# Split-precision feed-forward matmuls with a run-time weight check, and a rebalancing of the feed-forward work over the engines

A Trainium2 kernel in raw Bass, reviewed for correctness before it was run.

## The reference

~~~python
import numpy as np
import jax
import jax.numpy as jnp
def _softmax(x, axis=-1):
    return jax.nn.softmax(x, axis=axis)
def _gelu(x):
    return jax.nn.gelu(x, approximate=True)
def _silu(x):
    return jax.nn.silu(x)
def _sigmoid(x):
    return jax.nn.sigmoid(x)
def _layernorm(x, axis=-1, eps=1e-05):
    m = jnp.mean(x, axis=axis, keepdims=True)
    v = jnp.var(x, axis=axis, keepdims=True)
    return (x - m) / jnp.sqrt(v + eps)
def _scatter_add(tgt, idx, src, axis=0):
    return tgt.at[idx].add(src)
def _segment_sum(src, seg, n):
    return jax.ops.segment_sum(src, seg, n)
kernel_name = 'mk_xattn_ffn_d1_seqx_r8_c3c947'
def setup_inputs(seed: int=0):
    np.random.seed(seed)
    _w = jnp.asarray
    def _rec_inputs():
        import jax
        import jax.numpy as jnp
        _rk = jax.random.key(seed)
        x = 0.000341 + 1 * jax.random.normal(jax.random.fold_in(_rk, 1), (16, 128, 256), jnp.float32)
        _lenS = 128 - jax.random.randint(jax.random.fold_in(_rk, 7), (16,), 0, max(1, 128 // 4) + 1, jnp.int32)
        _lenS2 = 128 - jax.random.randint(jax.random.fold_in(_rk, 8), (16,), 0, max(1, 128 // 4) + 1, jnp.int32)
        _ctx_2048P = jax.random.normal(jax.random.fold_in(_rk, 11), (16, 16, 256), jnp.float32)
        _ctx_2048c = jax.random.dirichlet(jax.random.fold_in(_rk, 511), 0.3 * jnp.ones((16,), jnp.float32), (16, 128))
        _ctx_2048t = jnp.einsum('bsk,bkd->bsd', _ctx_2048c, _ctx_2048P)
        _ctx_2048t = _ctx_2048t * jax.lax.rsqrt(jnp.mean(jnp.square(_ctx_2048t)) + 1e-12) * 0.953939
        ctx_2048 = -1.47943e-05 + 1.00017 * (_ctx_2048t + 0.3 * jax.random.normal(jax.random.fold_in(_rk, 611), (16, 128, 256), jnp.float32))
        return (x, ctx_2048)
    x, ctx_2048 = _rec_inputs()
    def _L0_xattn_setup():
        import jax, jax.numpy as jnp
        import numpy as np
        def _wkv(time_decay, time_first, k, v):
            w = -jnp.exp(time_decay)
            u = time_first
            B, T, C = k.shape
            aa = jnp.zeros((B, C), dtype=k.dtype)
            bb = jnp.zeros((B, C), dtype=k.dtype)
            pp = jnp.full((B, C), -1e+38, dtype=k.dtype)
            def step(carry, kv_t):
                aa, bb, pp = carry
                kt, vt = kv_t
                ww = u + kt
                q = jnp.maximum(pp, ww)
                e1 = jnp.exp(pp - q)
                e2 = jnp.exp(ww - q)
                y_t = (e1 * aa + e2 * vt) / (e1 * bb + e2)
                ww2 = pp + w
                q2 = jnp.maximum(ww2, kt)
                e1b = jnp.exp(ww2 - q2)
                e2b = jnp.exp(kt - q2)
                new_carry = (e1b * aa + e2b * vt, e1b * bb + e2b, q2)
                return (new_carry, y_t)
            ks = jnp.transpose(k, (1, 0, 2))
            vs = jnp.transpose(v, (1, 0, 2))
            _, ys = jax.lax.scan(step, (aa, bb, pp), (ks, vs))
            return jnp.transpose(ys, (1, 0, 2))
        key = jax.random.key(seed)
        k1, k2, k3, k4 = jax.random.split(key, 4)
        B, T, C = (8, 128, 256)
        return {'batch_size': B, 'seq_len': T, 'embedding_dim': C, 'time_decay': jax.random.normal(k1, (C,), dtype=jnp.float32), 'time_first': jax.random.normal(k2, (C,), dtype=jnp.float32), 'k': jax.random.normal(k3, (B, T, C), dtype=jnp.float32), 'v': jax.random.normal(k4, (B, T, C), dtype=jnp.float32)}
    _L0_xattn_all = _L0_xattn_setup()
    _L0_xattn_in = {k: v for k, v in _L0_xattn_all.items() if k in ('time_decay', 'time_first')}
    del _L0_xattn_all
    def _L0_ffn_setup():
        import jax, jax.numpy as jnp
        import numpy as np
        D_MODEL = 256
        D_FF = 1024
        BATCH = 4
        SEQ = 256
        MAX_EXP = 4
        NUM_BITS = 8
        C_CHUNKS = 2
        SCALE = 0.1
        def _pow2_ternary(key, out_dim, in_dim, max_exp):
            k1, k2 = jax.random.split(key)
            t = jax.random.randint(k1, (out_dim, in_dim), -1, 2).astype(jnp.float32)
            e = jax.random.randint(k2, (out_dim, in_dim), 0, max_exp + 1).astype(jnp.float32)
            return t * jnp.exp2(-e)
        def _lookup_act(h):
            total_bits = NUM_BITS * C_CHUNKS
            qmax = 2 ** (total_bits - 1) - 1
            qmin = -2 ** (total_bits - 1)
            q = jnp.clip(jnp.round(h / SCALE), qmin, qmax)
            return jax.nn.gelu(q * SCALE)
        key = jax.random.key(seed)
        kx, k1, k2 = jax.random.split(key, 3)
        x = jax.random.normal(kx, (BATCH, SEQ, D_MODEL), dtype=jnp.float32)
        W1 = _pow2_ternary(k1, D_FF, D_MODEL, MAX_EXP)
        W2 = _pow2_ternary(k2, D_MODEL, D_FF, MAX_EXP)
        return {'x': x, 'W1': W1, 'W2': W2}
    _L0_ffn_all = _L0_ffn_setup()
    _L0_ffn_in = {k: v for k, v in _L0_ffn_all.items() if k in ('W1', 'W2')}
    del _L0_ffn_all
    return {'x': x, 'ctx_2048': ctx_2048, 'L0_xattn_time_decay': _L0_xattn_in['time_decay'], 'L0_xattn_time_first': _L0_xattn_in['time_first'], 'L0_ffn_W1': _L0_ffn_in['W1'], 'L0_ffn_W2': _L0_ffn_in['W2']}
def reference(x, ctx_2048, L0_xattn_time_decay, L0_xattn_time_first, L0_ffn_W1, L0_ffn_W2):
    import jax
    import jax.numpy as jnp
    def _L0_xattn_ref(batch_size, seq_len, embedding_dim, time_decay, time_first, k, v):
        import jax, jax.numpy as jnp
        import numpy as np
        def _wkv(time_decay, time_first, k, v):
            w = -jnp.exp(time_decay)
            u = time_first
            B, T, C = k.shape
            aa = jnp.zeros((B, C), dtype=k.dtype)
            bb = jnp.zeros((B, C), dtype=k.dtype)
            pp = jnp.full((B, C), -1e+38, dtype=k.dtype)
            def step(carry, kv_t):
                aa, bb, pp = carry
                kt, vt = kv_t
                ww = u + kt
                q = jnp.maximum(pp, ww)
                e1 = jnp.exp(pp - q)
                e2 = jnp.exp(ww - q)
                y_t = (e1 * aa + e2 * vt) / (e1 * bb + e2)
                ww2 = pp + w
                q2 = jnp.maximum(ww2, kt)
                e1b = jnp.exp(ww2 - q2)
                e2b = jnp.exp(kt - q2)
                new_carry = (e1b * aa + e2b * vt, e1b * bb + e2b, q2)
                return (new_carry, y_t)
            ks = jnp.transpose(k, (1, 0, 2))
            vs = jnp.transpose(v, (1, 0, 2))
            _, ys = jax.lax.scan(step, (aa, bb, pp), (ks, vs))
            return jnp.transpose(ys, (1, 0, 2))
        assert seq_len <= 128
        return _wkv(time_decay, time_first, k, v)
    def _L0_ffn_ref(x, W1, W2):
        import jax, jax.numpy as jnp
        import numpy as np
        D_MODEL = 256
        D_FF = 1024
        BATCH = 4
        SEQ = 256
        MAX_EXP = 4
        NUM_BITS = 8
        C_CHUNKS = 2
        SCALE = 0.1
        def _pow2_ternary(key, out_dim, in_dim, max_exp):
            k1, k2 = jax.random.split(key)
            t = jax.random.randint(k1, (out_dim, in_dim), -1, 2).astype(jnp.float32)
            e = jax.random.randint(k2, (out_dim, in_dim), 0, max_exp + 1).astype(jnp.float32)
            return t * jnp.exp2(-e)
        def _lookup_act(h):
            total_bits = NUM_BITS * C_CHUNKS
            qmax = 2 ** (total_bits - 1) - 1
            qmin = -2 ** (total_bits - 1)
            q = jnp.clip(jnp.round(h / SCALE), qmin, qmax)
            return jax.nn.gelu(q * SCALE)
        h = jnp.einsum('bsd,fd->bsf', x, W1)
        a = _lookup_act(h)
        return jnp.einsum('bsf,df->bsd', a, W2)
    x = x + _L0_xattn_ref(16, 128, 256, L0_xattn_time_decay, L0_xattn_time_first, _layernorm(x, axis=-1), ctx_2048)
    x = x + _L0_ffn_ref(_layernorm(x, axis=-1), L0_ffn_W1, L0_ffn_W2)
    return x
_drawn_inputs = setup_inputs
def setup_inputs(seed=0):
    import zlib
    import numpy as np
    out = dict(_drawn_inputs(seed))
    spreads = {}
    factors = {}
    for name, (base, spread) in spreads.items():
        noise = np.random.default_rng([zlib.crc32(name.encode()), seed]).standard_normal(out[name].shape)
        drawn = base * np.exp(spread * noise) if base else spread * noise
        out[name] = jnp.asarray(drawn.astype(out[name].dtype))
    for name, factor in factors.items():
        out[name] = (out[name] * factor).astype(out[name].dtype)
    return out
~~~

## The kernel before

This version passed the check below.

~~~python
from contextlib import ExitStack
import concourse.bass as bass
from concourse import mybir
P = 128
EPS = 1e-5
Q_SCALE = 0.1
Q_MAX = 32767.0
Q_MIN = -32768.0
ALU = mybir.AluOpType
ACT = mybir.ActivationFunctionType
F32 = mybir.dt.float32
I16 = mybir.dt.int16
def build_wkv_ffn(nc, x, ctx_v, time_decay, time_first, w1, w2, out):
    NB, T, C = x.shape
    F = w1.shape[0]
    CH = C // P
    FT = F // P
    GB = 4
    G = NB // GB
    GT = GB * T
    assert T == P and GT == 512 and CH == 2 and w2.shape == (C, F)
    A_BUF = 4
    Q_BUF = 3
    with ExitStack() as ctx:
        def sb(name, shape, dt=F32):
            return ctx.enter_context(nc.sbuf_tensor(name, shape, dt))
        def psum(name, shape):
            return ctx.enter_context(nc.psum_tensor(name, shape, F32))
        def sem(name):
            return ctx.enter_context(nc.semaphore(name))
        ident = sb("ident", [P, P])
        xs = sb("xs", [P, NB, C])
        vs = sb("vs", [P, NB, C])
        e_nat = sb("e_nat", [P, NB, C])
        ev_nat = sb("ev_nat", [P, NB, C])
        w1_nat = sb("w1_nat", [P, FT, C])
        w2_nat = sb("w2_nat", [P, CH, F])
        w1T = sb("w1T", [P, CH, F])
        w2T = sb("w2T", [P, FT, C])
        par = sb("par", [P, 2, CH])
        par_t = sb("par_t", [P, 3, CH])
        decay = sb("decay", [P, CH])
        em = sb("em", [P, CH])
        eu = sb("eu", [P, CH])
        keep = sb("keep", [P, 2 * GT])
        decay_row = sb("decay_row", [P, CH, 2 * GT])
        minus_half = sb("minus_half", [P, GB])
        st1 = sb("st1", [P, NB, 6])
        mv1 = sb("mv1", [P, NB, 2])
        ve1 = sb("ve1", [P, NB])
        rstd1 = sb("rstd1", [P, NB])
        nmr1 = sb("nmr1", [P, NB])
        st2 = sb("st2", [P, NB, 6])
        mv2 = sb("mv2", [P, NB, 2])
        ve2 = sb("ve2", [P, NB])
        rstd2 = sb("rstd2", [P, NB])
        state = sb("state", [P, CH, 2, GB, T])
        ee = sb("ee", [P, CH, 2, GB, T])
        numden = sb("numden", [P, 2, CH, GB, T])
        log_den = sb("log_den", [P, CH * GT])
        rden = sb("rden", [P, CH * GT])
        newton = sb("newton", [P, CH * GT])
        y_neg = sb("y_neg", [P, CH, GT])
        z = sb("z", [P, GB, C])
        zT = sb("zT", [P, 2, CH, GT])
        hq = sb("hq", [P, Q_BUF, GT], I16)
        act = sb("act", [P, A_BUF, GT])
        out_sb = sb("out_sb", [P, 2, GB, C])
        ps_wkv = psum("ps_wkv", [P, 2, GT])
        ps_yz = psum("ps_yz", [P, 2, GT])
        ps_h = psum("ps_h", [P, 2, GT])
        ps_o = psum("ps_o", [P, GB, C])
        x_in = [sem(f"x_in{g}") for g in range(G)]
        v_in = [sem(f"v_in{g}") for g in range(G)]
        par_in = sem("par_in")
        w1_in = sem("w1_in")
        w2_in = sem("w2_in")
        out_done = [sem(f"out_done{p}") for p in range(2)]
        consts_filled = sem("consts_filled")
        ident_ready = sem("ident_ready")
        par_steps = sem("par_steps")
        signs_ready = sem("signs_ready")
        coeffs_ready = sem("coeffs_ready")
        decay_ready = sem("decay_ready")
        stats1 = sem("stats1")
        aggr1 = sem("aggr1")
        var1_ready = sem("var1_ready")
        rstd1_ready = sem("rstd1_ready")
        nmr1_ready = sem("nmr1_ready")
        e_ready = sem("e_ready")
        ev_ready = sem("ev_ready")
        wkv_turned = sem("wkv_turned")
        scanned = sem("scanned")
        ee_ready = sem("ee_ready")
        numden_ready = sem("numden_ready")
        log_ready = sem("log_ready")
        rden_ready = sem("rden_ready")
        newton_ready = sem("newton_ready")
        y_ready = sem("y_ready")
        y_turned = sem("y_turned")
        x1_ready = sem("x1_ready")
        stats2 = sem("stats2")
        aggr2 = sem("aggr2")
        var2_ready = sem("var2_ready")
        rstd2_ready = sem("rstd2_ready")
        z_ready = sem("z_ready")
        z_turned = sem("z_turned")
        zT_ready = sem("zT_ready")
        w_turned = sem("w_turned")
        w_copied = sem("w_copied")
        h_ready = sem("h_ready")
        hq_ready = sem("hq_ready")
        act_ready = sem("act_ready")
        act_used = sem("act_used")
        sum_ready = sem("sum_ready")
        V, S, PL, PE = nc.vector, nc.scalar, nc.gpsimd, nc.tensor
        ps_free = [ps_h[:, 0, :], ps_h[:, 1, :],
                   ps_o[:, 0:2, :].rearrange("p b c -> p (b c)"), ps_o[:, 2:4, :].rearrange("p b c -> p (b c)")]
        def weight_step(n):
            if n < 4:
                h, q = n // 2, n % 2
                src = [w1_nat[:, 4 * q + i, h * P:(h + 1) * P] for i in range(4)]
                return src, w1T[:, h, 4 * q * P:(4 * q + 4) * P]
            m = n - 4
            src = [w2_nat[:, d, (2 * m + i) * P:(2 * m + i + 1) * P] for i in range(2) for d in range(CH)]
            return src, w2T[:, 2 * m:2 * m + 2, :].rearrange("p f c -> p (f c)")
        block = ctx.enter_context(nc.Block())
        @block.sync
        def _(sp):
            for g in range(G):
                b = slice(g * GB, (g + 1) * GB)
                sp.dma_start(xs[:, b, :], x[b].rearrange("b t c -> t b c")).then_inc(x_in[g], 16)
                if g == 0:
                    sp.dma_start(par[:, 0, :], time_decay.rearrange("(h p) -> p h", p=P),
                                 allow_slow_non_contiguous=True).then_inc(par_in, 16)
                    sp.dma_start(par[:, 1, :], time_first.rearrange("(h p) -> p h", p=P),
                                 allow_slow_non_contiguous=True).then_inc(par_in, 16)
                sp.dma_start(vs[:, b, :], ctx_v[b].rearrange("b t c -> t b c")).then_inc(v_in[g], 16)
                if g == 0:
                    sp.dma_start(w1_nat[:], w1.rearrange("(f p) c -> p f c", p=P)).then_inc(w1_in, 16)
                    sp.dma_start(w2_nat[:], w2.rearrange("(d p) f -> p d f", p=P)).then_inc(w2_in, 16)
            for g in range(G):
                sp.wait_ge(sum_ready, g + 1)
                sp.dma_start(out[g * GB:(g + 1) * GB].rearrange("b t c -> t b c"),
                             out_sb[:, g % 2]).then_inc(out_done[g % 2], 16)
            for p in range(2):
                sp.wait_ge(out_done[p], 16 * (G // 2))
        @block.gpsimd
        def _(pool):
            PL.memset(ident[:], 0.0).then_inc(consts_filled, 1)
            PL.memset(minus_half[:], -0.5).then_inc(consts_filled, 1)
            pool.wait_ge(consts_filled, 2)
            PL.affine_select(out=ident[:], in_=ident[:], compare_op=ALU.not_equal, fill=1.0, base=0,
                             pattern=[[-1, P]], channel_multiplier=1).then_inc(ident_ready, 1)
            def root1(g):
                b = slice(g * GB, (g + 1) * GB)
                pool.wait_ge(var1_ready, g + 1)
                PL.tensor_tensor(rstd1[:, b], ve1[:, b], minus_half[:], ALU.pow).then_inc(rstd1_ready, 1)
            def times_v(g):
                b = slice(g * GB, (g + 1) * GB)
                pool.wait_ge(e_ready, g + 1)
                pool.wait_ge(v_in[g], 16)
                PL.tensor_tensor(ev_nat[:, b, :], e_nat[:, b, :], vs[:, b, :], ALU.mult).then_inc(ev_ready, 1)
            def root2(g):
                b = slice(g * GB, (g + 1) * GB)
                pool.wait_ge(var2_ready, g + 1)
                PL.tensor_tensor(rstd2[:, b], ve2[:, b], minus_half[:], ALU.pow).then_inc(rstd2_ready, 1)
            root1(0)
            times_v(0)
            for g in range(1, G):
                root1(g)
            for g in range(1, G):
                times_v(g)
            for g in range(G):
                root2(g)
        @block.scalar
        def _(a):
            def coefficients():
                a.wait_ge(par_in, 32)
                S.activation(par_t[:, 0, :], par[:, 0, :], ACT.Exp).then_inc(par_steps, 1)
                a.wait_ge(par_steps, 1)
                S.activation(decay[:], par_t[:, 0, :], ACT.Exp, scale=-1.0).then_inc(coeffs_ready, 1)
                a.wait_ge(signs_ready, 2)
                S.activation(em[:], par_t[:, 1, :], ACT.Exp, scale=-1.0).then_inc(coeffs_ready, 1)
                S.activation(eu[:], par_t[:, 2, :], ACT.Exp).then_inc(coeffs_ready, 1)
            def exp_k(g):
                a.wait_ge(nmr1_ready, g + 1)
                for b in range(g * GB, (g + 1) * GB):
                    last = S.activation(e_nat[:, b, :], xs[:, b, :], ACT.Exp,
                                        scale=rstd1[:, b:b + 1], bias=nmr1[:, b:b + 1])
                last.then_inc(e_ready, 1)
            def scaled_copy(g, h):
                a.wait_ge(scanned, CH * g + h + 1)
                if g == 0 and h == 0:
                    a.wait_ge(coeffs_ready, 3)
                if g >= 1:
                    a.wait_ge(numden_ready, CH * (g - 1) + h + 1)
                S.activation(ee[:, h].rearrange("p a b t -> p (a b t)"),
                             ps_wkv[:].rearrange("p a n -> p (a n)"), ACT.Copy,
                             scale=eu[:, h:h + 1]).then_inc(ee_ready, 1)
            def reciprocal_guess(g):
                a.wait_ge(numden_ready, CH * (g + 1))
                S.activation(log_den[:], numden[:, 1].rearrange("p h b t -> p (h b t)"),
                             ACT.Ln).then_inc(log_ready, 1)
                a.wait_ge(log_ready, g + 1)
                if g >= 1:
                    a.wait_ge(newton_ready, 2 * g)
                S.activation(rden[:], log_den[:], ACT.Exp, scale=-1.0).then_inc(rden_ready, 1)
            def weights(n):
                a.wait_ge(w_turned, n + 1)
                S.activation(weight_step(n)[1], ps_free[n % 4], ACT.Copy).then_inc(w_copied, 1)
            def copy_z(g):
                a.wait_ge(z_turned, g + 1)
                if g >= 2:
                    a.wait_ge(h_ready, FT * (g - 1))
                S.activation(zT[:, g % 2].rearrange("p h t -> p (h t)"),
                             ps_yz[:].rearrange("p a n -> p (a n)"), ACT.Copy).then_inc(zT_ready, 1)
            def gelu(g, f):
                n = FT * g + f
                a.wait_ge(hq_ready, n + 1)
                if n >= A_BUF:
                    a.wait_ge(act_used, n - A_BUF + 1)
                S.activation(act[:, n % A_BUF], hq[:, n % Q_BUF], ACT.Gelu_apprx_tanh,
                             scale=Q_SCALE).then_inc(act_ready, 1)
            coefficients()
            exp_k(0)
            scaled_copy(0, 0)
            exp_k(1)
            scaled_copy(0, 1)
            for n in range(4):
                weights(n)
            reciprocal_guess(0)
            for n in range(4, 8):
                weights(n)
            exp_k(2)
            exp_k(3)
            copy_z(0)
            for g in range(G):
                for f in range(FT):
                    gelu(g, f)
                    if g + 1 < G:
                        if f in (0, 1):
                            scaled_copy(g + 1, f)
                        if f == 4:
                            reciprocal_guess(g + 1)
                if g + 1 < G:
                    copy_z(g + 1)
        @block.vector
        def _(v):
            def statistics1(g):
                v.wait_ge(x_in[g], 16)
                for b in range(g * GB, (g + 1) * GB):
                    last = V.bn_stats(st1[:, b, :], xs[:, b, :])
                last.then_inc(stats1, 1)
                v.wait_ge(stats1, g + 1)
                for b in range(g * GB, (g + 1) * GB):
                    last = V.bn_aggr(mv1[:, b, :], st1[:, b, :])
                last.then_inc(aggr1, 1)
                v.wait_ge(aggr1, g + 1)
                b = slice(g * GB, (g + 1) * GB)
                V.tensor_scalar(ve1[:, b], mv1[:, b, 1], EPS, None, ALU.add).then_inc(var1_ready, 1)
            def shift1(g):
                b = slice(g * GB, (g + 1) * GB)
                v.wait_ge(rstd1_ready, g + 1)
                V.scalar_tensor_tensor(out=nmr1[:, b], in0=mv1[:, b, 0], scalar=-1.0, in1=rstd1[:, b],
                                       op0=ALU.mult, op1=ALU.mult).then_inc(nmr1_ready, 1)
            def signs():
                v.wait_ge(par_in, 32)
                V.tensor_scalar(par_t[:, 1, :], par[:, 1, :], 0.0, None, ALU.max).then_inc(signs_ready, 1)
                V.tensor_scalar(par_t[:, 2, :], par[:, 1, :], 0.0, None, ALU.min).then_inc(signs_ready, 1)
            def decay_rows():
                V.memset(keep[:], 1.0).then_inc(decay_ready, 1)
                v.wait_ge(decay_ready, 1)
                V.memset(keep[:].rearrange("p (n t) -> p n t", t=T)[:, :, 0:1], 0.0).then_inc(decay_ready, 1)
                v.wait_ge(decay_ready, 2)
                v.wait_ge(coeffs_ready, 3)
                for h in range(CH):
                    V.tensor_scalar(decay_row[:, h, :], keep[:], decay[:, h:h + 1], None,
                                    ALU.mult).then_inc(decay_ready, 1)
                v.wait_ge(decay_ready, 4)
            def scan(g, h):
                v.wait_ge(wkv_turned, CH * g + h + 1)
                V.tensor_tensor_scan(state[:, h].rearrange("p a b t -> p (a b t)"), decay_row[:, h, :],
                                     ps_wkv[:].rearrange("p a n -> p (a n)"), 0.0,
                                     ALU.mult, ALU.add).then_inc(scanned, 1)
            def combine(g, h):
                v.wait_ge(scanned, CH * g + h + 1)
                v.wait_ge(ee_ready, CH * g + h + 1)
                for a in range(2):
                    V.scalar_tensor_tensor(out=numden[:, a, h, :, 1:T], in0=state[:, h, a, :, 0:T - 1],
                                           scalar=em[:, h:h + 1], in1=ee[:, h, a, :, 1:T],
                                           op0=ALU.mult, op1=ALU.add)
                V.scalar_tensor_tensor(out=numden[:, :, h, :, 0], in0=state[:, h, :, :, 0],
                                       scalar=em[:, h:h + 1], in1=ee[:, h, :, :, 0],
                                       op0=ALU.mult, op1=ALU.add).then_inc(numden_ready, 1)
            def newton_step(g):
                v.wait_ge(rden_ready, g + 1)
                V.tensor_tensor(newton[:], numden[:, 1].rearrange("p h b t -> p (h b t)"), rden[:],
                                ALU.mult).then_inc(newton_ready, 1)
                v.wait_ge(newton_ready, 2 * g + 1)
                V.scalar_tensor_tensor(out=newton[:], in0=newton[:], scalar=2.0, in1=rden[:],
                                       op0=ALU.subtract, op1=ALU.mult).then_inc(newton_ready, 1)
            def divide(g):
                v.wait_ge(newton_ready, 2 * g + 2)
                if g >= 1:
                    v.wait_ge(y_turned, g)
                V.tensor_tensor(y_neg[:].rearrange("p h t -> p (h t)"),
                                numden[:, 0].rearrange("p h b t -> p (h b t)"), newton[:],
                                ALU.mult).then_inc(y_ready, 1)
            def add_attention(g):
                b = slice(g * GB, (g + 1) * GB)
                v.wait_ge(y_turned, g + 1)
                V.tensor_tensor(xs[:, b, :].rearrange("p b c -> p (b c)"),
                                xs[:, b, :].rearrange("p b c -> p (b c)"),
                                ps_yz[:].rearrange("p a n -> p (a n)"), ALU.subtract).then_inc(x1_ready, 1)
            def statistics2(g):
                v.wait_ge(x1_ready, g + 1)
                for b in range(g * GB, (g + 1) * GB):
                    last = V.bn_stats(st2[:, b, :], xs[:, b, :])
                last.then_inc(stats2, 1)
                v.wait_ge(stats2, g + 1)
                for b in range(g * GB, (g + 1) * GB):
                    last = V.bn_aggr(mv2[:, b, :], st2[:, b, :])
                last.then_inc(aggr2, 1)
                v.wait_ge(aggr2, g + 1)
                b = slice(g * GB, (g + 1) * GB)
                V.tensor_scalar(ve2[:, b], mv2[:, b, 1], EPS, None, ALU.add).then_inc(var2_ready, 1)
            def normalise2(g):
                v.wait_ge(rstd2_ready, g + 1)
                if g >= 1:
                    v.wait_ge(z_turned, g)
                for i in range(GB):
                    b = g * GB + i
                    last = V.tensor_scalar(z[:, i, :], xs[:, b, :], mv2[:, b, 0:1], rstd2[:, b:b + 1],
                                           ALU.subtract, ALU.mult)
                last.then_inc(z_ready, 1)
            def quantise(g, f):
                n = FT * g + f
                v.wait_ge(h_ready, n + 1)
                if n >= Q_BUF:
                    v.wait_ge(act_ready, n - Q_BUF + 1)
                V.tensor_scalar(hq[:, n % Q_BUF], ps_h[:, n % 2, :], 1.0 / Q_SCALE, None,
                                ALU.mult).then_inc(hq_ready, 1)
            def add_ffn(g):
                b = slice(g * GB, (g + 1) * GB)
                v.wait_ge(act_used, FT * (g + 1))
                if g >= 2:
                    v.wait_ge(out_done[g % 2], 16 * (g // 2))
                V.tensor_tensor(out_sb[:, g % 2].rearrange("p b c -> p (b c)"),
                                xs[:, b, :].rearrange("p b c -> p (b c)"),
                                ps_o[:].rearrange("p b c -> p (b c)"), ALU.add).then_inc(sum_ready, 1)
            statistics1(0)
            signs()
            shift1(0)
            decay_rows()
            statistics1(1)
            scan(0, 0)
            shift1(1)
            combine(0, 0)
            scan(0, 1)
            combine(0, 1)
            statistics1(2)
            shift1(2)
            newton_step(0)
            divide(0)
            statistics1(3)
            shift1(3)
            add_attention(0)
            statistics2(0)
            normalise2(0)
            for g in range(G):
                for f in range(FT):
                    quantise(g, f)
                    if g + 1 < G:
                        if f in (0, 1):
                            scan(g + 1, f)
                        if f in (2, 3):
                            combine(g + 1, f - 2)
                        if f == 5:
                            newton_step(g + 1)
                            divide(g + 1)
                        if f == 6:
                            add_attention(g + 1)
                            statistics2(g + 1)
                        if f == 7:
                            normalise2(g + 1)
                add_ffn(g)
        @block.tensor
        def _(pe):
            def turn_wkv(g, h):
                u = CH * g + h
                if u >= 1:
                    pe.wait_ge(scanned, u)
                    pe.wait_ge(ee_ready, u)
                pe.wait_ge(ev_ready, g + 1)
                for a, src in enumerate((ev_nat, e_nat)):
                    for i in range(GB):
                        last = PE.transpose(ps_wkv[:, a, i * T:(i + 1) * T],
                                            src[:, g * GB + i, h * P:(h + 1) * P], ident[:])
                last.then_inc(wkv_turned, 1)
            def turn_weights(n):
                if n == 0:
                    pe.wait_ge(w1_in, 16)
                if n == 4:
                    pe.wait_ge(w2_in, 16)
                if n >= 4:
                    pe.wait_ge(w_copied, n - 3)
                for i, src in enumerate(weight_step(n)[0]):
                    last = PE.transpose(ps_free[n % 4][:, i * P:(i + 1) * P], src, ident[:])
                last.then_inc(w_turned, 1)
            def turn_y(g):
                pe.wait_ge(y_ready, g + 1)
                if g >= 1:
                    pe.wait_ge(zT_ready, g)
                for i in range(GB):
                    for h in range(CH):
                        lo = (i % 2) * C + h * P
                        last = PE.transpose(ps_yz[:, i // 2, lo:lo + P],
                                            y_neg[:, h, i * T:(i + 1) * T], ident[:])
                last.then_inc(y_turned, 1)
            def turn_z(g):
                pe.wait_ge(x1_ready, g + 1)
                pe.wait_ge(z_ready, g + 1)
                for h in range(CH):
                    for i in range(GB):
                        last = PE.transpose(ps_yz[:, h, i * T:(i + 1) * T],
                                            z[:, i, h * P:(h + 1) * P], ident[:])
                last.then_inc(z_turned, 1)
            def hidden(g, f):
                n = FT * g + f
                if f == 0:
                    pe.wait_ge(zT_ready, g + 1)
                if n == 0:
                    pe.wait_ge(w_copied, 8)
                if n >= 2:
                    pe.wait_ge(hq_ready, n - 1)
                for h in range(CH):
                    last = PE.matmul(ps_h[:, n % 2, :], w1T[:, h, f * P:(f + 1) * P], zT[:, g % 2, h, :],
                                     start=(h == 0), stop=(h == CH - 1))
                last.then_inc(h_ready, 1)
            def project(g, f):
                n = FT * g + f
                if f == 0 and g >= 1:
                    pe.wait_ge(sum_ready, g)
                pe.wait_ge(act_ready, n + 1)
                for i in range(GB):
                    last = PE.matmul(ps_o[:, i, :], act[:, n % A_BUF, i * T:(i + 1) * T], w2T[:, f, :],
                                     start=(f == 0 and i % 2 == 0), stop=(f == FT - 1),
                                     skip_group_check=True)
                last.then_inc(act_used, 1)
            pe.wait_ge(ident_ready, 1)
            turn_wkv(0, 0)
            for n in range(4):
                turn_weights(n)
            turn_wkv(0, 1)
            for n in range(4, 8):
                turn_weights(n)
            turn_y(0)
            turn_z(0)
            LAG = 2
            for g in range(G):
                for f in range(FT):
                    hidden(g, f)
                    if g + 1 < G:
                        if f in (0, 1):
                            turn_wkv(g + 1, f)
                        if f == 6:
                            turn_y(g + 1)
                    n = FT * g + f
                    if f >= LAG:
                        project(g, f - LAG)
                for f in range(FT - LAG, FT):
                    project(g, f)
                if g + 1 < G:
                    turn_z(g + 1)
_INS = ["x", "ctx_2048", "L0_xattn_time_decay", "L0_xattn_time_first", "L0_ffn_W1", "L0_ffn_W2"]
def kernel(**inputs):
    import numpy as _np
    import concourse.bacc as _bacc
    from concourse import mybir as _mybir
    from concourse.bass_utils import run_bass_kernel_spmd as _run
    nc = _bacc.Bacc("TRN2", target_bir_lowering=False, num_devices=1)
    arrays, args = {}, []
    for name in _INS:
        a = _np.ascontiguousarray(inputs[name])
        arrays[f"in_{name}"] = a
        args.append(nc.dram_tensor(f"in_{name}", a.shape, _mybir.dt.from_np(a.dtype), kind="ExternalInput").ap())
    shape = arrays["in_x"].shape
    args.append(nc.dram_tensor("out_dram", shape, _mybir.dt.float32, kind="ExternalOutput").ap())
    build_wkv_ffn(nc, *args)
    r = _run(nc, [arrays], core_ids=[0])
    return r.results[0]["out_dram"]
~~~

## The change

The feed-forward matmuls move from fp32 to 16-bit operands without giving up accuracy. The weights are ternary powers of two and should be exact in bf16, and each fp32 activation is scaled and split into an fp16 high part and an fp16 low part. A run-time comparison counts weights that bf16 does not hold exactly, and TensorE branches to the fp32 path if there are any. Quantising is shared by ScalarE and VectorE, the high parts by GpSimd and VectorE, and the projection lag grows to 3.

~~~diff
--- before.py
+++ after.py
@@ -9,8 +9,14 @@
 ALU = mybir.AluOpType
 ACT = mybir.ActivationFunctionType
 F32 = mybir.dt.float32
 I16 = mybir.dt.int16
+I32 = mybir.dt.int32
+F16 = mybir.dt.float16
+BF16 = mybir.dt.bfloat16
+Z_SCALE = 2048.0
+A_SCALE = 16.0
+AX_X = mybir.AxisListType.X
 def build_wkv_ffn(nc, x, ctx_v, time_decay, time_first, w1, w2, out):
     NB, T, C = x.shape
     F = w1.shape[0]
     CH = C // P
@@ -20,8 +26,13 @@
     GT = GB * T
     assert T == P and GT == 512 and CH == 2 and w2.shape == (C, F)
     A_BUF = 4
     Q_BUF = 3
+    LAG = 3
+    POOL_HIGH = (1, 3, 5, 7)
+    ACT_QUANT = (0, 2, 4, 6)
+    def done_by(owned, n):
+        return sum(m % FT in owned for m in range(n + 1))
     with ExitStack() as ctx:
         def sb(name, shape, dt=F32):
             return ctx.enter_context(nc.sbuf_tensor(name, shape, dt))
         def psum(name, shape):
@@ -36,8 +47,14 @@
         w1_nat = sb("w1_nat", [P, FT, C])
         w2_nat = sb("w2_nat", [P, CH, F])
         w1T = sb("w1T", [P, CH, F])
         w2T = sb("w2T", [P, FT, C])
+        w1Tb = sb("w1Tb", [P, CH, F], BF16)
+        w2Tb = sb("w2Tb", [P, FT, C], BF16)
+        differs = sb("differs", [P, 8, GT])
+        n_differs = sb("n_differs", [P, 8])
+        ones = sb("ones", [P, 1])
+        inexact = sb("inexact", [1, 1], I32)
         par = sb("par", [P, 2, CH])
         par_t = sb("par_t", [P, 3, CH])
         decay = sb("decay", [P, CH])
         em = sb("em", [P, CH])
@@ -62,10 +79,14 @@
         newton = sb("newton", [P, CH * GT])
         y_neg = sb("y_neg", [P, CH, GT])
         z = sb("z", [P, GB, C])
         zT = sb("zT", [P, 2, CH, GT])
+        zT_hi = sb("zT_hi", [P, 2, CH, GT], F16)
+        zT_lo = sb("zT_lo", [P, 2, CH, GT], F16)
         hq = sb("hq", [P, Q_BUF, GT], I16)
         act = sb("act", [P, A_BUF, GT])
+        act_hi = sb("act_hi", [P, A_BUF, GT], F16)
+        act_lo = sb("act_lo", [P, A_BUF, GT], F16)
         out_sb = sb("out_sb", [P, 2, GB, C])
         ps_wkv = psum("ps_wkv", [P, 2, GT])
         ps_yz = psum("ps_yz", [P, 2, GT])
         ps_h = psum("ps_h", [P, 2, GT])
@@ -107,10 +128,20 @@
         z_turned = sem("z_turned")
         zT_ready = sem("zT_ready")
         w_turned = sem("w_turned")
         w_copied = sem("w_copied")
+        w_rounded = sem("w_rounded")
+        w_compared = sem("w_compared")
+        differs_summed = sem("differs_summed")
+        inexact_ready = sem("inexact_ready")
+        zT_hi_ready = sem("zT_hi_ready")
+        zT_lo_ready = sem("zT_lo_ready")
+        hi_by_pool = sem("hi_by_pool")
+        hi_by_dve = sem("hi_by_dve")
+        act_lo_ready = sem("act_lo_ready")
         h_ready = sem("h_ready")
-        hq_ready = sem("hq_ready")
+        hq_by_dve = sem("hq_by_dve")
+        hq_by_act = sem("hq_by_act")
         act_ready = sem("act_ready")
         act_used = sem("act_used")
         sum_ready = sem("sum_ready")
         V, S, PL, PE = nc.vector, nc.scalar, nc.gpsimd, nc.tensor
@@ -119,12 +150,15 @@
         def weight_step(n):
             if n < 4:
                 h, q = n // 2, n % 2
                 src = [w1_nat[:, 4 * q + i, h * P:(h + 1) * P] for i in range(4)]
-                return src, w1T[:, h, 4 * q * P:(4 * q + 4) * P]
+                f = slice(4 * q * P, (4 * q + 4) * P)
+                return src, w1T[:, h, f], w1Tb[:, h, f], 1.0
             m = n - 4
             src = [w2_nat[:, d, (2 * m + i) * P:(2 * m + i + 1) * P] for i in range(2) for d in range(CH)]
-            return src, w2T[:, 2 * m:2 * m + 2, :].rearrange("p f c -> p (f c)")
+            f = slice(2 * m, 2 * m + 2)
+            return (src, w2T[:, f, :].rearrange("p f c -> p (f c)"),
+                    w2Tb[:, f, :].rearrange("p f c -> p (f c)"), A_SCALE)
         block = ctx.enter_context(nc.Block())
         @block.sync
         def _(sp):
             for g in range(G):
@@ -148,9 +182,10 @@
         @block.gpsimd
         def _(pool):
             PL.memset(ident[:], 0.0).then_inc(consts_filled, 1)
             PL.memset(minus_half[:], -0.5).then_inc(consts_filled, 1)
-            pool.wait_ge(consts_filled, 2)
+            PL.memset(ones[:], 1.0).then_inc(consts_filled, 1)
+            pool.wait_ge(consts_filled, 3)
             PL.affine_select(out=ident[:], in_=ident[:], compare_op=ALU.not_equal, fill=1.0, base=0,
                              pattern=[[-1, P]], channel_multiplier=1).then_inc(ident_ready, 1)
             def root1(g):
                 b = slice(g * GB, (g + 1) * GB)
@@ -160,20 +195,34 @@
                 b = slice(g * GB, (g + 1) * GB)
                 pool.wait_ge(e_ready, g + 1)
                 pool.wait_ge(v_in[g], 16)
                 PL.tensor_tensor(ev_nat[:, b, :], e_nat[:, b, :], vs[:, b, :], ALU.mult).then_inc(ev_ready, 1)
+            def high_part(g, f):
+                n = FT * g + f
+                pool.wait_ge(act_ready, n + 1)
+                if n >= A_BUF:
+                    pool.wait_ge(act_used, n - A_BUF + 1)
+                PL.tensor_scalar(act_hi[:, n % A_BUF], act[:, n % A_BUF], A_SCALE, 1.0,
+                                 ALU.mult, ALU.mult).then_inc(hi_by_pool, 1)
             def root2(g):
                 b = slice(g * GB, (g + 1) * GB)
                 pool.wait_ge(var2_ready, g + 1)
                 PL.tensor_tensor(rstd2[:, b], ve2[:, b], minus_half[:], ALU.pow).then_inc(rstd2_ready, 1)
             root1(0)
             times_v(0)
-            for g in range(1, G):
+            root1(1)
+            times_v(1)
+            for g in range(2, G):
                 root1(g)
-            for g in range(1, G):
+            root2(0)
+            for g in range(2, G):
                 times_v(g)
             for g in range(G):
-                root2(g)
+                for f in range(FT):
+                    if f in POOL_HIGH:
+                        high_part(g, f)
+                    if g + 1 < G and f == 6:
+                        root2(g + 1)
         @block.scalar
         def _(a):
             def coefficients():
                 a.wait_ge(par_in, 32)
@@ -207,22 +256,35 @@
                     a.wait_ge(newton_ready, 2 * g)
                 S.activation(rden[:], log_den[:], ACT.Exp, scale=-1.0).then_inc(rden_ready, 1)
             def weights(n):
                 a.wait_ge(w_turned, n + 1)
-                S.activation(weight_step(n)[1], ps_free[n % 4], ACT.Copy).then_inc(w_copied, 1)
+                _, full, _, scale = weight_step(n)
+                S.activation(full, ps_free[n % 4], ACT.Copy, scale=scale).then_inc(w_copied, 1)
             def copy_z(g):
                 a.wait_ge(z_turned, g + 1)
                 if g >= 2:
                     a.wait_ge(h_ready, FT * (g - 1))
                 S.activation(zT[:, g % 2].rearrange("p h t -> p (h t)"),
-                             ps_yz[:].rearrange("p a n -> p (a n)"), ACT.Copy).then_inc(zT_ready, 1)
+                             ps_yz[:].rearrange("p a n -> p (a n)"), ACT.Copy,
+                             scale=Z_SCALE).then_inc(zT_ready, 1)
+            def quantise(g, f):
+                n = FT * g + f
+                a.wait_ge(h_ready, n + 1)
+                if n >= Q_BUF:
+                    a.wait_ge(act_ready, n - Q_BUF + 1)
+                S.activation(hq[:, n % Q_BUF], ps_h[:, n % 2, :], ACT.Identity,
+                             scale=1.0 / (Q_SCALE * Z_SCALE)).then_inc(hq_by_act, 1)
             def gelu(g, f):
                 n = FT * g + f
-                a.wait_ge(hq_ready, n + 1)
+                if f in ACT_QUANT:
+                    a.wait_ge(hq_by_act, done_by(ACT_QUANT, n))
+                else:
+                    a.wait_ge(hq_by_dve, n + 1 - done_by(ACT_QUANT, n))
                 if n >= A_BUF:
                     a.wait_ge(act_used, n - A_BUF + 1)
                 S.activation(act[:, n % A_BUF], hq[:, n % Q_BUF], ACT.Gelu_apprx_tanh,
                              scale=Q_SCALE).then_inc(act_ready, 1)
+            S.preload_act_table_set("natural_log_exp_and_others")
             coefficients()
             exp_k(0)
             scaled_copy(0, 0)
             exp_k(1)
@@ -236,14 +298,19 @@
             exp_k(3)
             copy_z(0)
             for g in range(G):
                 for f in range(FT):
-                    gelu(g, f)
+                    if f in ACT_QUANT:
+                        quantise(g, f)
+                    if f >= 1:
+                        gelu(g, f - 1)
                     if g + 1 < G:
                         if f in (0, 1):
                             scaled_copy(g + 1, f)
                         if f == 4:
+                            S.preload_act_table_set("natural_log_exp_and_others")
                             reciprocal_guess(g + 1)
+                gelu(g, FT - 1)
                 if g + 1 < G:
                     copy_z(g + 1)
         @block.vector
         def _(v):
@@ -333,23 +400,59 @@
                     b = g * GB + i
                     last = V.tensor_scalar(z[:, i, :], xs[:, b, :], mv2[:, b, 0:1], rstd2[:, b:b + 1],
                                            ALU.subtract, ALU.mult)
                 last.then_inc(z_ready, 1)
+            def round_weights(n):
+                v.wait_ge(w_copied, n + 1)
+                _, full, rounded, scale = weight_step(n)
+                V.tensor_scalar(rounded, full, 1.0 / scale, None, ALU.mult).then_inc(w_rounded, 1)
+                v.wait_ge(w_rounded, n + 1)
+                V.scalar_tensor_tensor(out=differs[:, n, :], in0=rounded, scalar=scale, in1=full,
+                                       op0=ALU.mult, op1=ALU.not_equal,
+                                       accum_out=n_differs[:, n:n + 1]).then_inc(w_compared, 1)
+            def judge_weights():
+                v.wait_ge(differs_summed, 1)
+                V.tensor_reduce(inexact[:], ps_free[0][0:1, 0:8], AX_X, ALU.add).then_inc(inexact_ready, 1)
+            def split_z(g):
+                v.wait_ge(zT_ready, g + 1)
+                if g >= 2:
+                    v.wait_ge(h_ready, FT * (g - 1))
+                flat = [t[:, g % 2].rearrange("p h t -> p (h t)") for t in (zT, zT_hi, zT_lo)]
+                V.tensor_copy(flat[1], flat[0]).then_inc(zT_hi_ready, 1)
+                v.wait_ge(zT_hi_ready, g + 1)
+                V.tensor_tensor(flat[2], flat[0], flat[1], ALU.subtract).then_inc(zT_lo_ready, 1)
+            def high_part(g, f):
+                n = FT * g + f
+                v.wait_ge(act_ready, n + 1)
+                if n >= A_BUF:
+                    v.wait_ge(act_used, n - A_BUF + 1)
+                V.tensor_scalar(act_hi[:, n % A_BUF], act[:, n % A_BUF], A_SCALE, None,
+                                ALU.mult).then_inc(hi_by_dve, 1)
+            def low_part(g, f):
+                n = FT * g + f
+                if f in POOL_HIGH:
+                    v.wait_ge(hi_by_pool, done_by(POOL_HIGH, n))
+                else:
+                    v.wait_ge(hi_by_dve, n + 1 - done_by(POOL_HIGH, n))
+                V.scalar_tensor_tensor(out=act_lo[:, n % A_BUF], in0=act[:, n % A_BUF], scalar=A_SCALE,
+                                       in1=act_hi[:, n % A_BUF], op0=ALU.mult,
+                                       op1=ALU.subtract).then_inc(act_lo_ready, 1)
             def quantise(g, f):
                 n = FT * g + f
                 v.wait_ge(h_ready, n + 1)
                 if n >= Q_BUF:
                     v.wait_ge(act_ready, n - Q_BUF + 1)
-                V.tensor_scalar(hq[:, n % Q_BUF], ps_h[:, n % 2, :], 1.0 / Q_SCALE, None,
-                                ALU.mult).then_inc(hq_ready, 1)
+                V.tensor_scalar(hq[:, n % Q_BUF], ps_h[:, n % 2, :], 1.0 / (Q_SCALE * Z_SCALE), None,
+                                ALU.mult).then_inc(hq_by_dve, 1)
             def add_ffn(g):
                 b = slice(g * GB, (g + 1) * GB)
                 v.wait_ge(act_used, FT * (g + 1))
                 if g >= 2:
                     v.wait_ge(out_done[g % 2], 16 * (g // 2))
-                V.tensor_tensor(out_sb[:, g % 2].rearrange("p b c -> p (b c)"),
-                                xs[:, b, :].rearrange("p b c -> p (b c)"),
-                                ps_o[:].rearrange("p b c -> p (b c)"), ALU.add).then_inc(sum_ready, 1)
+                V.scalar_tensor_tensor(out=out_sb[:, g % 2].rearrange("p b c -> p (b c)"),
+                                       in0=ps_o[:].rearrange("p b c -> p (b c)"), scalar=1.0 / A_SCALE,
+                                       in1=xs[:, b, :].rearrange("p b c -> p (b c)"),
+                                       op0=ALU.mult, op1=ALU.add).then_inc(sum_ready, 1)
             statistics1(0)
             signs()
             shift1(0)
             decay_rows()
@@ -364,27 +467,44 @@
             newton_step(0)
             divide(0)
             statistics1(3)
             shift1(3)
+            for n in range(4):
+                round_weights(n)
             add_attention(0)
             statistics2(0)
+            for n in range(4, 8):
+                round_weights(n)
             normalise2(0)
+            judge_weights()
+            split_z(0)
             for g in range(G):
                 for f in range(FT):
-                    quantise(g, f)
+                    if f not in ACT_QUANT:
+                        quantise(g, f)
+                    if f >= 2:
+                        if f - 2 not in POOL_HIGH:
+                            high_part(g, f - 2)
+                        low_part(g, f - 2)
                     if g + 1 < G:
                         if f in (0, 1):
                             scan(g + 1, f)
-                        if f in (2, 3):
-                            combine(g + 1, f - 2)
+                        if f in (1, 2):
+                            combine(g + 1, f - 1)
                         if f == 5:
                             newton_step(g + 1)
                             divide(g + 1)
                         if f == 6:
                             add_attention(g + 1)
                             statistics2(g + 1)
                         if f == 7:
                             normalise2(g + 1)
+                for f in (FT - 2, FT - 1):
+                    if f not in POOL_HIGH:
+                        high_part(g, f)
+                    low_part(g, f)
+                if g + 1 < G:
+                    split_z(g + 1)
                 add_ffn(g)
         @block.tensor
         def _(pe):
             def turn_wkv(g, h):
@@ -425,30 +545,57 @@
                     for i in range(GB):
                         last = PE.transpose(ps_yz[:, h, i * T:(i + 1) * T],
                                             z[:, i, h * P:(h + 1) * P], ident[:])
                 last.then_inc(z_turned, 1)
-            def hidden(g, f):
+            def ask_weights():
+                pe.wait_ge(w_compared, 8)
+                PE.matmul(ps_free[0][0:1, 0:8], ones[:], n_differs[:], start=True,
+                          stop=True).then_inc(differs_summed, 1)
+                pe.wait_ge(inexact_ready, 1)
+                return pe.value_load(inexact[0:1, 0:1])
+            def hidden(g, f, split):
                 n = FT * g + f
                 if f == 0:
-                    pe.wait_ge(zT_ready, g + 1)
-                if n == 0:
-                    pe.wait_ge(w_copied, 8)
+                    pe.wait_ge(zT_lo_ready, g + 1)
                 if n >= 2:
-                    pe.wait_ge(hq_ready, n - 1)
-                for h in range(CH):
-                    last = PE.matmul(ps_h[:, n % 2, :], w1T[:, h, f * P:(f + 1) * P], zT[:, g % 2, h, :],
-                                     start=(h == 0), stop=(h == CH - 1))
+                    if (n - 2) % FT in ACT_QUANT:
+                        pe.wait_ge(hq_by_act, done_by(ACT_QUANT, n - 2))
+                    else:
+                        pe.wait_ge(hq_by_dve, n - 1 - done_by(ACT_QUANT, n - 2))
+                weights, parts = (w1Tb, (zT_hi, zT_lo)) if split else (w1T, (zT,))
+                products = [(h, part) for h in range(CH) for part in parts]
+                for k, (h, part) in enumerate(products):
+                    last = PE.matmul(ps_h[:, n % 2, :], weights[:, h, f * P:(f + 1) * P],
+                                     part[:, g % 2, h, :], start=(k == 0), stop=(k == len(products) - 1))
                 last.then_inc(h_ready, 1)
-            def project(g, f):
+            def project(g, f, split):
                 n = FT * g + f
                 if f == 0 and g >= 1:
                     pe.wait_ge(sum_ready, g)
-                pe.wait_ge(act_ready, n + 1)
+                pe.wait_ge(act_lo_ready, n + 1)
+                weights, parts = (w2Tb, (act_hi, act_lo)) if split else (w2T, (act,))
                 for i in range(GB):
-                    last = PE.matmul(ps_o[:, i, :], act[:, n % A_BUF, i * T:(i + 1) * T], w2T[:, f, :],
-                                     start=(f == 0 and i % 2 == 0), stop=(f == FT - 1),
-                                     skip_group_check=True)
+                    for part in parts:
+                        last = PE.matmul(ps_o[:, i, :], part[:, n % A_BUF, i * T:(i + 1) * T],
+                                         weights[:, f, :],
+                                         start=(f == 0 and i % 2 == 0 and part is parts[0]),
+                                         stop=(f == FT - 1), skip_group_check=True)
                 last.then_inc(act_used, 1)
+            def feed_forward(split):
+                for g in range(G):
+                    for f in range(FT):
+                        hidden(g, f, split)
+                        if g + 1 < G:
+                            if f in (0, 1):
+                                turn_wkv(g + 1, f)
+                            if f == 6:
+                                turn_y(g + 1)
+                        if f >= LAG:
+                            project(g, f - LAG, split)
+                    for f in range(FT - LAG, FT):
+                        project(g, f, split)
+                    if g + 1 < G:
+                        turn_z(g + 1)
             pe.wait_ge(ident_ready, 1)
             turn_wkv(0, 0)
             for n in range(4):
                 turn_weights(n)
@@ -456,24 +603,13 @@
             for n in range(4, 8):
                 turn_weights(n)
             turn_y(0)
             turn_z(0)
-            LAG = 2
-            for g in range(G):
-                for f in range(FT):
-                    hidden(g, f)
-                    if g + 1 < G:
-                        if f in (0, 1):
-                            turn_wkv(g + 1, f)
-                        if f == 6:
-                            turn_y(g + 1)
-                    n = FT * g + f
-                    if f >= LAG:
-                        project(g, f - LAG)
-                for f in range(FT - LAG, FT):
-                    project(g, f)
-                if g + 1 < G:
-                    turn_z(g + 1)
+            changed = ask_weights()
+            with pe.If(changed):
+                feed_forward(split=False)
+            with pe.Else():
+                feed_forward(split=True)
 _INS = ["x", "ctx_2048", "L0_xattn_time_decay", "L0_xattn_time_first", "L0_ffn_W1", "L0_ffn_W2"]
 def kernel(**inputs):
     import numpy as _np
     import concourse.bacc as _bacc
~~~

## The check

The check is the build for the chip, then a run in the instruction-level simulator with its race detector on. The run must end, and the outputs must be finite and agree with the reference within bounds. The ways it can end:

A. it passes
B. a data race: two accesses to the same memory (SBUF, PSUM or DRAM) that nothing orders, a PSUM bank conflict among them
C. a semaphore race: a wait that different increments can meet, or an increment or clear that is not ordered with a wait and can change what the wait sees
D. deadlock or hang: instructions wait on each other for ever, whether the build finds the cycle, the simulator stops, or the run times out
E. NaN or inf turns up in an output or on the way
F. wrong values: finite, but they differ from the reference by more than the check allows
G. a read of memory that was never written or still holds another tile's data, or an access out of bounds
H. the build refuses the kernel: no space, an operand or instruction that the hardware rules do not allow, or a check of the builder such as low-precision accumulation
I. the chip stops the program with an error

## The review, before the run

**SBUF space (least trusted).** Every tensor is entered on one `ExitStack` through `sb(...)`, so all are live at once and none shares bytes. Bytes per partition:

- `ident` and the four [P, 16, 256] tensors: 512 + 4·16384 = 66048.
- `w1_nat`, `w2_nat`, `w1T`, `w2T`: 32768, running total 98816.
- New `w1Tb`, `w2Tb`: 8192, total 107008.
- New `differs` [P, 8, 512] fp32: 16384, total 123392.
- `n_differs`, `ones`, `inexact`, parameters, `minus_half` and statistics: 1464. `keep` and `decay_row`: 12288. Total 137144.
- `state`, `ee`, `numden`: 24576, total 161720.
- `log_den`, `rden`, `newton`, `y_neg`, `z`: 20480, total 182200.
- `zT` 8192, new `zT_hi` and `zT_lo` 8192, total 198584.
- `hq` 3072, `act` 8192, new `act_hi` and `act_lo` 8192, `out_sb` 8192, total 226232.

That is 220.9 KiB. The version before needed 185232 bytes, 180.9 KiB. The Trainium skill's SBUF page gives trn2 224 KiB of active memory per partition, about 208 KiB (212992 bytes) of it usable after the 16 KiB DMA-descriptor scratch. `Bacc("TRN2", target_bir_lowering=False, num_devices=1)` passes nothing that gives the scratch back. The request is about 13 KB over. It fits only if the scratch is not reserved.

**Weight check.** `round_weights(n)` waits `w_copied` n+1 and orders its own read with `w_rounded`. PE waits `w_compared` 8, which implies all eight ScalarE copies are done, so overwriting `ps_free[0]` is safe. DVE reads it after `differs_summed`; PE loads the value after `inexact_ready`. `ones` is covered by `consts_filled` 3, then `ident_ready`. Either branch gives right numbers, so the accumulator's exact meaning matters little.

**ps_h and hq.** Even n are quantised by ScalarE, odd n by VectorE. `hidden(n)` waits for the quantiser of n−2: n=4 needs `hq_by_act` 2, n=5 needs `hq_by_dve` 2. Each counter has one incrementing engine. `hq` slot reuse waits `act_ready` n−2, which is gelu(n−3).

**act, act_hi, act_lo.** `gelu(n)` and `high_part(n)` wait `act_used` n−3. `project(n-4)` waited `act_lo_ready`, which follows both readers of `act`. `low_part` inherits the slot wait from the high part: n=7 needs `hi_by_pool` 4, n=6 needs `hi_by_dve` 4. Both match.

**zT.** `copy_z(g)` for g≥2 waits `h_ready` 8(g−1). That implies `zT_lo_ready` g−1, so `split_z(g-2)` has finished reading. `split_z` waits for the same hidden matmuls before it rewrites the parts.

**Progress.** With LAG 3, `project(0)` follows `hidden(3)`, which needs only `quantise(1)`. `gelu(4)` needs `project(0)`, which needs `low_part(0)`, issued at VectorE f=2. `turn_z(1)` follows `project(7)`; `split_z(1)` precedes `add_ffn(0)` and needs nothing from it. GpSimd's early `root2(0)` needs `var2_ready` 1, available before any high part. No cycle found.

**PSUM groups.** All eight banks are used, as before. In `project` only the first part of i=0 and i=2 sets `start`. Columns of i=1 and i=3 find clear bits and overwrite, then the low part adds.

**Numerics.** |z| is at most 16, so 2048·z stays within 32768 and inside fp16. With hidden values around a few tens, 16·act is a few hundred. High plus low holds about 22 bits. Scales cancel in both branches through `1.0 / (Q_SCALE * Z_SCALE)` and `1.0 / A_SCALE`. ScalarE's rounding to int16 must match VectorE's; this is a small doubt.

**Other build doubts.** These are the bf16 by fp16 operand mix, the int32 output of an add `tensor_reduce`, and the `pe.If` / `pe.Else` form.

Synchronisation closes everywhere it was traced; the space sum does not.

A 0.18, B 0.03, C 0.01, D 0.03, E 0.01, F 0.04, G 0.01, H 0.68, I 0.01

Forecast: H

## The result

The version was refused by the build.

~~~text
AssertionError: ran out of SBUF while allocating tensor act_hi (dt.float16[128, 4, 512]); need 4096B, have 2816B (base=226528, top=229344)
  line 626, in kernel: build_wkv_ffn(nc, *args)
  line 87, in build_wkv_ffn: act_hi = sb("act_hi", [P, A_BUF, GT], F16)
  line 37, in sb: return ctx.enter_context(nc.sbuf_tensor(name, shape, dt))
~~~

## The repair

A later version passed the same check. Against the failing version:

~~~diff
--- before.py
+++ after.py
@@ -41,18 +41,18 @@
             return ctx.enter_context(nc.semaphore(name))
         ident = sb("ident", [P, P])
         xs = sb("xs", [P, NB, C])
-        vs = sb("vs", [P, NB, C])
+        ev_nat = sb("ev_nat", [P, NB, C])
         e_nat = sb("e_nat", [P, NB, C])
-        ev_nat = sb("ev_nat", [P, NB, C])
         w1_nat = sb("w1_nat", [P, FT, C])
         w2_nat = sb("w2_nat", [P, CH, F])
         w1T = sb("w1T", [P, CH, F])
         w2T = sb("w2T", [P, FT, C])
         w1Tb = sb("w1Tb", [P, CH, F], BF16)
         w2Tb = sb("w2Tb", [P, FT, C], BF16)
-        differs = sb("differs", [P, 8, GT])
+        differs = sb("differs", [P, 2, GT], BF16)
         n_differs = sb("n_differs", [P, 8])
         ones = sb("ones", [P, 1])
+        n_inexact = sb("n_inexact", [1, 1])
         inexact = sb("inexact", [1, 1], I32)
         par = sb("par", [P, 2, CH])
         par_t = sb("par_t", [P, 3, CH])
@@ -169,7 +169,7 @@
                                  allow_slow_non_contiguous=True).then_inc(par_in, 16)
                     sp.dma_start(par[:, 1, :], time_first.rearrange("(h p) -> p h", p=P),
                                  allow_slow_non_contiguous=True).then_inc(par_in, 16)
-                sp.dma_start(vs[:, b, :], ctx_v[b].rearrange("b t c -> t b c")).then_inc(v_in[g], 16)
+                sp.dma_start(ev_nat[:, b, :], ctx_v[b].rearrange("b t c -> t b c")).then_inc(v_in[g], 16)
                 if g == 0:
                     sp.dma_start(w1_nat[:], w1.rearrange("(f p) c -> p f c", p=P)).then_inc(w1_in, 16)
                     sp.dma_start(w2_nat[:], w2.rearrange("(d p) f -> p d f", p=P)).then_inc(w2_in, 16)
@@ -195,7 +195,7 @@
                 b = slice(g * GB, (g + 1) * GB)
                 pool.wait_ge(e_ready, g + 1)
                 pool.wait_ge(v_in[g], 16)
-                PL.tensor_tensor(ev_nat[:, b, :], e_nat[:, b, :], vs[:, b, :], ALU.mult).then_inc(ev_ready, 1)
+                PL.tensor_tensor(ev_nat[:, b, :], e_nat[:, b, :], ev_nat[:, b, :], ALU.mult).then_inc(ev_ready, 1)
             def high_part(g, f):
                 n = FT * g + f
                 pool.wait_ge(act_ready, n + 1)
@@ -406,12 +406,14 @@
                 _, full, rounded, scale = weight_step(n)
                 V.tensor_scalar(rounded, full, 1.0 / scale, None, ALU.mult).then_inc(w_rounded, 1)
                 v.wait_ge(w_rounded, n + 1)
-                V.scalar_tensor_tensor(out=differs[:, n, :], in0=rounded, scalar=scale, in1=full,
+                V.scalar_tensor_tensor(out=differs[:, n % 2, :], in0=rounded, scalar=scale, in1=full,
                                        op0=ALU.mult, op1=ALU.not_equal,
                                        accum_out=n_differs[:, n:n + 1]).then_inc(w_compared, 1)
             def judge_weights():
                 v.wait_ge(differs_summed, 1)
-                V.tensor_reduce(inexact[:], ps_free[0][0:1, 0:8], AX_X, ALU.add).then_inc(inexact_ready, 1)
+                V.tensor_reduce(n_inexact[:], ps_free[0][0:1, 0:8], AX_X, ALU.add).then_inc(inexact_ready, 1)
+                v.wait_ge(inexact_ready, 1)
+                V.tensor_copy(inexact[:], n_inexact[:]).then_inc(inexact_ready, 1)
             def split_z(g):
                 v.wait_ge(zT_ready, g + 1)
                 if g >= 2:
@@ -550,7 +552,7 @@
                 pe.wait_ge(w_compared, 8)
                 PE.matmul(ps_free[0][0:1, 0:8], ones[:], n_differs[:], start=True,
                           stop=True).then_inc(differs_summed, 1)
-                pe.wait_ge(inexact_ready, 1)
+                pe.wait_ge(inexact_ready, 2)
                 return pe.value_load(inexact[0:1, 0:1])
             def hidden(g, f, split):
                 n = FT * g + f
~~~

## Which parts matter

Each of these was run through the same check:

- the repair without its part at lines 44 to 46 (from `vs = sb("vs", [P, NB, C])`) of the failing version: passed the check
- only the part of the repair at lines 53 to 56 (from `differs = sb("differs", [P, 8, GT])`) of the failing version: was refused by the build ("IndexError: index 2 for dimension 1 is out of range [0, 2) for [128, 2, 512]. Note bass does not support negative indexing. /   line 627, in kernel: build_wkv_ffn(nc, *args) /   line 316, in build_wkv_ffn: @block.vector")
- the repair without its part at lines 409 to 409 (from `V.scalar_tensor_tensor(out=differs[:, n, :], in0=rounded, scalar=scale`) of the failing version: was refused by the build ("IndexError: index 2 for dimension 1 is out of range [0, 2) for [128, 2, 512]. Note bass does not support negative indexing. /   line 628, in kernel: build_wkv_ffn(nc, *args) /   line 315, in build_wkv_ffn: @block.vector")
- the repair without its part at lines 414 to 553 (from `V.tensor_reduce(inexact[:], ps_free[0][0:1, 0:8], AX_X, ALU.add).then_`) of the failing version: was refused by the build ("ValueError: Not accumulating in float32! This might be a precision bug. Fix or silence `with nc.allow_low_precision(reason=...):` /   line 626, in kernel: build_wkv_ffn(nc, *args) /   line 315, in build_wkv_ffn: @block.vector")
- only the part of the repair at lines 172 to 172 (from `sp.dma_start(vs[:, b, :], ctx_v[b].rearrange("b t c -> t b c")).then_i`) of the failing version: was refused by the build, as before
- only the part of the repair at lines 198 to 198 (from `PL.tensor_tensor(ev_nat[:, b, :], e_nat[:, b, :], vs[:, b, :], ALU.mul`) of the failing version: was refused by the build, as before

## Why

**The fault.** The tensors ask for more SBUF per partition than the allocator has left for them. Each `sb(...)` call runs `return ctx.enter_context(nc.sbuf_tensor(name, shape, dt))` on one `ExitStack`, so nothing is freed before the kernel is finished and no two tensors share bytes.

The version before asked for 185232 bytes per partition. The change adds 41000:

- `differs = sb("differs", [P, 8, GT])`: 16384.
- `w1Tb` and `w2Tb`: 8192.
- `zT_hi` and `zT_lo`: 8192.
- `act_hi` and `act_lo`: 8192.
- `n_differs`, `ones`, `inexact`: 40.

**How the message comes about.** The tensors up to and including `act` add up to 209848 bytes. The tool reports `base=226528`, which is 16680 more. That fits the 16 KiB DMA-descriptor scratch plus 296 bytes, but the tool does not name what fills it. The top is 229344, so 2816 bytes remain. `act_hi` needs 4·512·2 = 4096, and the build stops there. `act_lo` (4096) and `out_sb` (8192) were never reached. All three would end at 226528 + 16384 = 242912, which is 13568 past the top.

**What removes it.** `differs = sb("differs", [P, 2, GT], BF16)` takes 2048 bytes and saves 14336, just above 13568. The run with only lines 53 to 56 got past every allocation, with `vs` still allocated. It failed later, in the vector block, on `index 2 for dimension 1 is out of range [0, 2)`. So line 409, `differs[:, n % 2, :]`, must go with it; the run without line 409 failed the same way.

This is a cure. No line reads `differs`. Only `accum_out=n_differs[:, n:n + 1]` is used, so the tensor is a dump for the elementwise result.

**A second refusal behind the first.** `V.tensor_reduce(inexact[:], ps_free[0][0:1, 0:8], AX_X, ALU.add)` accumulates into an int32 tensor. The repair without lines 414 to 553 was refused with `Not accumulating in float32!`. The repair reduces into the fp32 `n_inexact`, copies that to `inexact`, and raises the PE wait to `inexact_ready` 2. It meets the check rather than silencing it with `nc.allow_low_precision`.

**What is not needed.** Dropping `vs` saves 16384 bytes, but the repair without lines 44 to 46 passed with `vs` still allocated. Lines 172 and 198, which load into `ev_nat` and multiply in place, serve only that drop. Each of them alone left the build refused as before.

**Not settled.** No run keeps lines 172 and 198 in their old form with the rest of the repair (not run), though its allocations equal those of the passing run. Dropping `vs` while keeping the large `differs` would save enough by the same sum (not run). What the 296 bytes are is not shown.

## On a chip

The chip has no more room as long as the descriptor scratch is reserved: 226232 bytes of tensors, which alone would fit, plus the 16 KiB descriptor scratch exceed the 224 KiB active per partition that the Trainium skill's page "SBUF — State Buffer" gives for trn2. The second refusal looks like the builder's caution only. The code bounds the count at 128·8·512 = 524288, below the 2^24 up to which the skill's page "VectorE: DVE Perf Modes" calls integer values exact in the engine's fp32 arithmetic; no run tests it.

## The review in hindsight

The forecast was right, and the deciding step was adding up every tensor per partition: 226232 bytes against about 208 KiB usable, "about 13 KB over". The tool's figures give 13568 bytes over. The review also saw that one `ExitStack` keeps all tensors live, which is what makes a plain sum valid.

One flaw is real. The review listed "the int32 output of an add `tensor_reduce`" among other build doubts and left it unworked. It was a second refusal, hidden behind the first, as the run without lines 414 to 553 shows. The line itself shows an add reduction whose output `inexact` is declared `I32`.

The other two build doubts, the bf16 by fp16 operands and the `pe.If` / `pe.Else` form, were unfounded: the later version keeps both and passed. The review also did not point out that nothing reads `differs`, which made most of its 16 KiB cheap to give back.

## What to carry to other kernels

When a change adds buffers to a kernel that holds all its tensors for its whole life, add up the bytes per partition and compare with the 224 KiB of trn2 less the 16 KiB descriptor scratch. Look first at outputs that nobody reads, such as the elementwise result of an instruction wanted only for its accumulator; check whether they can be narrower and reused, with the writes to a shared slot kept in order. A build stops at its first refusal, so check the remaining new instructions too, in particular an add reduction whose output is not fp32.
